# A change to a kernel

A Trainium2 kernel in raw Bass. Each change is traced through the code before it is run; then its result is given, and at the end why.

## The inputs

From the reference program:

~~~python
kernel_name = 'mk_adaln_ffn_d1_seqx_r2_428bd9'
~~~

The reference program's inputs, by name, type and shape:

~~~text
x: float32 [32, 128, 2048]
cond_128: float32 [32, 128]
L0_cond_W0: float32 [128, 128]
L0_cond_b0: float32 [128]
L0_cond_W1: float32 [128, 128]
L0_cond_b1: float32 [128]
L0_cond_W2: float32 [128, 8]
L0_cond_b2: float32 [8]
L0_cond_weight: float32 [8, 128, 128, 1]
L0_cond_bias_k: float32 [8, 128]
L0_ffn_W_base: float32 [2048, 2048]
L0_ffn_b_base: float32 [2048]
L0_ffn_W_router: float32 [8, 2048]
L0_ffn_b_router: float32 [8]
L0_ffn_lora_A: float32 [8, 2048, 16]
L0_ffn_lora_B: float32 [8, 16, 2048]
~~~

## The kernel

This version passes the check below. Parts that the changes do not touch are left out, as marked.

~~~python
import concourse.bass as bass
from concourse import mybir
from contextlib import ExitStack
F32 = mybir.dt.float32
F32R = mybir.dt.float32r
ALU = mybir.AluOpType
ACT = mybir.ActivationFunctionType
AX = mybir.AxisListType
BATCH = 32
CH = 128
HID = 2048
DOUT = 2048
EXP = 8
RANK = 16
KERN = 8
P = 128
ER = EXP * RANK
RT = ER + EXP
HALVES = 2
BANK = 512
BANKS = DOUT // HALVES // BANK
CHUNKS = HID // P
CPP = 2
PIECES = CHUNKS // CPP
# ... lines 25 to 31 stand in the diff
def arrival_order():
# ... lines 33 to 41 stand in the diff
        for i in range(PIECES):
            piece = step * PIECES + i + AHEAD
            if piece < NPIECES:
                order.append(("x", piece))
# ... lines 46 to 58 stand in the diff
              index["x", (BATCH + 2) * PIECES + AHEAD] - (BATCH + 2) * PIECES - AHEAD]
    def at(step, i):
        if isinstance(step, int):
            return index["x", step * PIECES + i]
        return None
    with ExitStack() as ctx:
        def sb(name, shape, dt=F32):
# ... lines 66 to 81 stand in the diff
        kern = sb("kern", [P, KERN, CH])
# ... lines 83 to 93 stand in the diff
        mixb = sb("mixb", [P, BATCH])
        att_bc = sb("att_bc", [P, BATCH * KERN])
        brt_bc = sb("brt_bc", [P, EXP])
        ranked = sb("ranked", [P, 3, 2 * EXP])
        inv_k = sb("inv_k", [P, EXP])
        tau = sb("tau", [P, 1])
        taus = sb("taus", [P, EXP])
# ... lines 101 to 127 stand in the diff
        route_step = sem("route_step")
        hw_ready = sem("hw_ready")
# ... lines 130 to 137 stand in the diff
        fin_step = sem("fin_step")
        final_done = sem("final_done")
        res_in = [sem(f"res_in{q}") for q in range(2)]
        res_biased = sem("res_biased")
        stored = [[sem(f"stored{q}{j}") for j in range(BANKS)] for q in range(2)]
        bias_in = sem("bias_in")
        pack_in = sem("pack_in")
        small_in = sem("small_in")
        kern_in = sem("kern_in")
        const_step = sem("const_step")
        consts = sem("consts")
        c_mm = sem("c_mm")
        c_act = sem("c_act")
        c_dve = sem("c_dve")
        c_step = sem("c_step")
        block = ctx.enter_context(nc.Block())
        MIX_STEPS = KERN + 1
        ROUTE_STEPS = 10
        FORI = (1, BATCH // 2)
        SHORT = (1, BATCH // 2 - 1)
        def arrival(step, i, half):
            if isinstance(step, int):
                return index["x", step * PIECES + i + AHEAD]
            return step * PIECES + (i + AHEAD + behind[half])
        def arrival_slot(i, half):
            return (i + AHEAD + behind[half]) % RAW
        def raw_view(item):
# ... lines 165 to 181 stand in the diff
                if not isinstance(n, int) or n >= RAW:
                    sp.wait_ge(split_done, n - RAW + 1)
                sp.dma_start(dst, src).then_inc(raw_in[slot], 16)
            def load_item(item):
                n = index[item]
# ... lines 187 to 195 stand in the diff
                else:
                    src = x_pieces[(item[1] // PIECES) % BATCH, item[1] % PIECES, :, :]
                load(n, n % RAW, dst, src)
            def load_step(m, par, half):
                step = m * 2 + par
                b = step - half * BATCH
                static = isinstance(m, int)
                for i in range(PIECES):
                    if static:
                        piece = step * PIECES + i + AHEAD
                        if piece < NPIECES:
                            load_item(("x", piece))
                        for item in extras_after(step, i):
                            load_item(item)
                    else:
                        over = (i + AHEAD) // PIECES
# ... lines 212 to 225 stand in the diff
            sp.dma_start(brt_bc[:, :], b_router.partition_broadcast(P)).then_inc(small_in, 16)
# ... lines 227 to 233 stand in the diff
                load_step(k, 0, 0)
                load_step(k, 1, 0)
            load_step(BATCH // 2 - 1, 0, 0)
            load_step(BATCH // 2 - 1, 1, 0)
            load_step(BATCH // 2, 0, 1)
            load_step(BATCH // 2, 1, 1)
            with sp.Fori(*SHORT) as k:
# ... lines 241 to 245 left out
            for q in range(2):
                for j in range(BANKS):
                    sp.wait_ge(stored[q][j], STEPS // 2 * 16)
        @block.gpsimd
        def _(pool):
            nc.gpsimd.memset(ident[:, :], 0.0).then_inc(const_step, 1)
            pool.wait_ge(const_step, 1)
            nc.gpsimd.affine_select(out=ident[:, :], in_=ident[:, :], compare_op=ALU.not_equal, fill=1.0,
                                    base=0, pattern=[[-1, P]], channel_multiplier=1).then_inc(consts, 1)
            nc.gpsimd.memset(ones_r[:, :].bitcast(F32), 1.0).then_inc(consts, 1)
            nc.gpsimd.memset(ranked[:, :, :], 0.0).then_inc(consts, 1)
            for e in range(EXP):
                nc.gpsimd.memset(inv_k[:, e:e + 1], 1.0 / (e + 1)).then_inc(consts, 1)
            def add_bias(pm, q):
                pool.wait_ge(res_in[q], pm * 16 + 16)
                for j in range(BANKS):
                    nc.gpsimd.tensor_tensor(out=res[:, q, j, :], in0=res[:, q, j, :],
                                            in1=bias_bc[:, j * BANK:(j + 1) * BANK], op=ALU.add).then_inc(res_biased, 1)
            for half in range(HALVES):
# ... lines 265 to 267 left out
                pool.dma_start(bias_bc[:, :], b_base[c0:c0 + BANKS * BANK].partition_broadcast(P)).then_inc(bias_in, 16)
                pool.wait_ge(bias_in, 16 * half + 16)
# ... lines 270 to 273 left out
        def _(act):
            def hi_item(item):
                n = index[item]
                src, hi, _ = raw_view(item)
                act.wait_ge(raw_in[n % RAW], (n // RAW + 1) * 16)
                if item[0] == "x" and item[1] >= XSLOTS:
                    act.wait_ge(pieces_used, item[1] - XSLOTS + 1)
                if item[0] == "w" and item[1] == 1:
                    act.wait_ge(pieces_used, (BATCH - 1) * PIECES + item[2] // CPP + 1)
                if item[0] == "b" and item[1] == 1:
                    act.wait_ge(out_done, BATCH * BANKS)
                nc.scalar.activation(hi, src, ACT.Copy).then_inc(hi_done, 1)
            def load_rows(m, par, b, half):
                for j in range(BANKS):
                    if not isinstance(m, int) or m >= 1:
                        act.wait_ge(stored[par][j], m * 16)
                c0 = half * BANKS * BANK
                act.dma_start(res[:, par, :, :].rearrange("p a n -> p (a n)"),
                              x_rows[bass.ds(b, 1), :, c0:c0 + BANKS * BANK].rearrange("a p n -> p (a n)"))\
                   .then_inc(res_in[par], 16)
            def hi_step(m, par, half):
                static = isinstance(m, int)
                step = m * 2 + par
                q = (par + 1) % 2
                pm = m - 1 + par
                prev = step - 1
                phalf = prev // BATCH if static else half
                pb = prev % BATCH if static else prev - half * BATCH
                last = static and step == STEPS
# ... lines 303 to 307 left out
                for i in range(PIECES):
                    if static:
                        piece = step * PIECES + i + AHEAD
                        if piece < NPIECES:
                            hi_item(("x", piece))
                        for item in extras_after(step, i):
                            hi_item(item)
                    else:
                        slot = arrival_slot(i, half)
                        xs = (i + AHEAD) % XSLOTS
                        lap = (i + AHEAD + behind[half]) // RAW + 1
                        act.wait_ge(raw_in[slot], (step * (PIECES // RAW) + lap) * 16)
                        act.wait_ge(pieces_used, step * PIECES + (i + AHEAD - XSLOTS + 1))
                        nc.scalar.activation(x_hi[:, xs, :], raw[:, slot, 0:PW], ACT.Copy).then_inc(hi_done, 1)
                    if i == 0:
                        if static and step == 1:
                            act.wait_ge(wsum_done, 1)
                            nc.scalar.activation(wsum_bc[:, :], ps_o[:, :, :].rearrange("p a n -> p (a n)"), ACT.Copy)\
                              .then_inc(wsum_ready, 1)
# ... lines 327 to 373 stand in the diff
                hi_step(k, 0, 0)
                hi_step(k, 1, 0)
            hi_step(BATCH // 2 - 1, 0, 0)
            hi_step(BATCH // 2 - 1, 1, 0)
            hi_step(BATCH // 2, 0, 1)
            hi_step(BATCH // 2, 1, 1)
            with act.Fori(*SHORT) as k:
# ... lines 381 to 386 left out
        def _(dve):
            def minus(out, a, hi):
                return nc.vector.tensor_tensor(out=out, in0=a, in1=hi.bitcast(F32), op=ALU.subtract)
            def lo_item(item):
                n = index[item]
                src, hi, lo = raw_view(item)
                dve.wait_ge(hi_done, n + 1)
                minus(lo, src, hi).then_inc(split_done, 1)
            def mix_kernels(step, b, par, static):
                base = step * MIX_STEPS
                if not static or step >= 2:
                    dve.wait_ge(out_done, (step - 1) * BANKS)
                for k in range(KERN):
                    coef = att_bc[:, bass.ds(b * KERN + k, 1)]
                    if k == 0:
                        nc.vector.tensor_scalar(mix[:, :], kern[:, k, :], coef, None, ALU.mult).then_inc(mix_step, 1)
                    else:
                        nc.vector.scalar_tensor_tensor(out=mix[:, :], in0=kern[:, k, :], scalar=coef, in1=mix[:, :],
                                                       op0=ALU.mult, op1=ALU.add).then_inc(mix_step, 1)
                    dve.wait_ge(mix_step, base + (k + 1))
# ... lines 407 to 421 stand in the diff
                def then(ins):
                    stage[0] += 1
                    ins.then_inc(route_step, 1)
                    dve.wait_ge(route_step, base + stage[0])
                dve.wait_ge(vmix_done, prev + 1)
# ... lines 427 to 433 stand in the diff
                stage[0] += 1
                mixed(slice(0, ER)).then_inc(route_step, 1)
                dve.wait_ge(consts, 3 + EXP)
                then(nc.vector.max(ranked[:, 0, EXP:2 * EXP], logits))
                for s, (a, o) in zip((1, 2, 4), ((0, 1), (1, 2), (2, 0))):
                    dst = taus[:, :] if s == 4 else ranked[:, o, EXP:2 * EXP]
                    then(nc.vector.tensor_tensor(out=dst, in0=ranked[:, a, EXP:2 * EXP],
                                                 in1=ranked[:, a, EXP - s:2 * EXP - s], op=ALU.add))
                then(nc.vector.scalar_tensor_tensor(out=taus[:, :], in0=taus[:, :], scalar=-1.0, in1=inv_k[:, :],
                                                    op0=ALU.add, op1=ALU.mult))
                then(nc.vector.reduce_max(tau[:, :], taus[:, :], AX.X))
                then(nc.vector.tensor_scalar(wts[:, :], logits, tau[:, 0:1], 0.0, ALU.subtract, ALU.max))
                nc.vector.tensor_tensor(out=hw[:, :].rearrange("p (e r) -> p e r", r=RANK),
# ... lines 447 to 455 stand in the diff
                                               scalar=mixb[:, bass.ds(pb, 1)], in1=ps_o[:, j, :],
                                               op0=ALU.mult, op1=ALU.add).then_inc(fin_step, 1)
                dve.wait_ge(fin_step, prev * BANKS + j + 1)
                dve.wait_ge(res_biased, prev * BANKS + j + 1)
                nc.vector.tensor_tensor(out=res[:, q, j, :], in0=res[:, q, j, :], in1=ps_o[:, j, :], op=ALU.add)\
                  .then_inc(final_done, 1)
            def lo_step(m, par, half):
                static = isinstance(m, int)
                step = m * 2 + par
                q = (par + 1) % 2
                prev = step - 1
                phalf = prev // BATCH if static else half
                pb = prev % BATCH if static else prev - half * BATCH
                for i in range(PIECES):
                    if static:
                        piece = step * PIECES + i + AHEAD
                        if piece < NPIECES:
                            lo_item(("x", piece))
                        for item in extras_after(step, i):
                            lo_item(item)
                    else:
                        slot = arrival_slot(i, half)
                        xs = (i + AHEAD) % XSLOTS
# ... lines 479 to 508 stand in the diff
                      .then_inc(c_step, 1)
                    dve.wait_ge(c_step, 1)
# ... lines 511 to 542 stand in the diff
                lo_step(k, 1, 0)
            lo_step(BATCH // 2 - 1, 0, 0)
            lo_step(BATCH // 2 - 1, 1, 0)
            lo_step(BATCH // 2, 0, 1)
            lo_step(BATCH // 2, 1, 1)
            with dve.Fori(*SHORT) as k:
# ... lines 549 to 552 left out
            lo_step(BATCH, 0, 1)
        @block.tensor
        def _(pe):
            mm = nc.tensor.matmul
            def chunk(c, par, half):
# ... lines 558 to 588 stand in the diff
                    pe.wait_ge(wsum_ready, 1)
                if j == 0:
                    pe.wait_ge(mix_split, prev + 1)
# ... lines 592 to 602 stand in the diff
                step = m * 2 + par
                q = (par + 1) % 2
                prev = step - 1
                phalf = prev // BATCH if static else half
                has_prev = not static or step > 0
                has_base = not static or step < STEPS
                for i in range(PIECES):
                    if has_base:
# ... lines 611 to 630 stand in the diff
                        attention(i)
# ... lines 632 to 680 stand in the diff
                mm_step(k + BATCH // 2, 0, 1)
                mm_step(k + BATCH // 2, 1, 1)
            mm_step(BATCH, 0, 1)
def kernel(**inputs):
    import numpy as np
    import concourse.bacc as bacc
    from concourse.bass_utils import run_bass_kernel_spmd
# ... lines 688 to 698 stand in the diff
        "weight": a["L0_cond_weight"][..., 0].transpose(2, 0, 1),
        "bias_k": a["L0_cond_bias_k"],
        "b2": a["L0_cond_b2"],
        "cond_pack": np.concatenate([a["cond_128"].T, a["L0_cond_W0"], a["L0_cond_W1"], a["L0_cond_W2"],
                                     a["L0_cond_b0"][:, None], a["L0_cond_b1"][:, None]], axis=1),
# ... lines 704 to 706 left out
    for name, v in laid.items():
        v = np.ascontiguousarray(v)
        arrays[f"in_{name}"] = v
        args.append(nc.dram_tensor(f"in_{name}", v.shape, mybir.dt.from_np(v.dtype), kind="ExternalInput").ap())
    args.append(nc.dram_tensor("out_0", (BATCH, CH, DOUT), F32, kind="ExternalOutput").ap())
    args.append(nc.dram_tensor("hwt_spill", (BATCH, P, 2 * P), F32, kind="Internal").ap())
    build(nc, *args)
    r = run_bass_kernel_spmd(nc, [arrays], core_ids=[0])
    return r.results[0]["out_0"]
~~~

## The check

Each version is built for the chip and then run in the instruction-level simulator with its race detector on. The run must end, and the outputs must be finite and agree with the reference within bounds. A version can fail by a data race, a semaphore race, a deadlock, NaN or inf, wrong values, a read of memory that it has not written, or a refusal by the build. The simulator fills memory that was never written with NaN and refuses most reads of bytes that still belong to an earlier tile. The race detector takes semaphore waits and drains, with what follows from them, as order. Queue order serves between TensorE's matmuls and transposes, except in the row-tile case below; on another engine it does not order a compute instruction's write after an earlier compute instruction's read, whatever the distance. It also counts as data races, when nothing orders them, two engines on one PSUM bank and 32-partition quadrant, reads included; two matmuls from different row tiles of one tiling mode into one bank and quadrant; and two Pool instructions in which different Q7 cores both read or both write the same 16 partitions, the cores being counted from each operand's start partition. A wait on an engine's compute instruction covers its earlier compute instructions. Most reads of SBUF or PSUM bytes last written under another tensor's name are refused, padding included.

## Change 1, to the kernel above

~~~diff
--- before.py
+++ after.py
@@ -25,7 +25,13 @@
 PW = CPP * CH
 XSLOTS = 4
 RAW = 4
-RT_CH = 4
+WR = BANKS * BANK + RT
+TILES = 2
+WIDE = [WR // TILES, BANKS * BANK // TILES]
+SEGS = [[(0, 388), (388, 776), (776, WR)], [(0, BANK), (BANK, 2 * BANK)]]
+VCOL = BANKS * BANK
+VBANK = len(SEGS[0]) - 1
+SEG_TOTAL = [0, BATCH * len(SEGS[0])]
 AHEAD = 3
 STEPS = HALVES * BATCH
 NPIECES = STEPS * PIECES
@@ -33,9 +39,7 @@
     order = []
     for i in range(PIECES):
         order.append(("x", i))
-        if i % (RT_CH // CPP) == 0:
-            order.append(("rt", i * CPP // RT_CH))
-        order += [("w", 0, c, j) for c in range(CPP * i, CPP * i + CPP) for j in range(BANKS)]
+        order += [("w", 0, c, j) for c in range(CPP * i, CPP * i + CPP) for j in range(TILES)]
     order += [("x", PIECES + i) for i in range(AHEAD)]
     order += [("b", 0, j) for j in range(BANKS)]
     for step in range(1, STEPS):
@@ -46,13 +50,14 @@
             order += extras_after(step, i)
     return order
 def extras_after(step, i):
-    late = (step - (BATCH - 1)) * PIECES + i - 1
-    if 0 <= late < PIECES:
-        return [("w", 1, c, j) for c in range(CPP * late, CPP * late + CPP) for j in range(BANKS)]
-    if step == BATCH + 1 and i == 0:
+    slot = (step - (BATCH - 1)) * PIECES + i - 1
+    if 0 <= slot < 2 * PIECES:
+        chunks = range(min(slot * 5 // 4, CHUNKS), min((slot + 1) * 5 // 4, CHUNKS))
+        return [("w", 1, c, j) for c in chunks for j in range(TILES)]
+    if step == BATCH + 1 and i == 1:
         return [("b", 1, j) for j in range(BANKS)]
     return []
-def build(nc, x_pieces, x_rows, w_tiles, rt_tiles, lora_b, b_base, b_router, weight, bias_k, b2, cond_pack, out, spill):
+def build(nc, x_pieces, x_rows, w_tiles0, w_tiles1, lora_b, b_base, b_router, weight, bias_k, b2, cond_pack, out, spill):
     order = arrival_order()
     index = {item: n for n, item in enumerate(order)}
     behind = [index["x", 2 * PIECES] - 2 * PIECES,
@@ -66,16 +71,15 @@
             return ctx.enter_context(nc.sbuf_tensor(name, shape, dt))
         def sem(name):
             return ctx.enter_context(nc.semaphore(name))
-        w_hi = sb("w_hi", [P, CHUNKS, BANKS * BANK], F32R)
-        w_lo = sb("w_lo", [P, CHUNKS, BANKS * BANK], F32R)
-        rt_hl = sb("rt_hl", [P, CHUNKS, 2 * RT], F32R)
+        w_hi = sb("w_hi", [P, CHUNKS, WR], F32R)
+        w_lo = sb("w_lo", [P, CHUNKS, WR], F32R)
         b_hi = sb("b_hi", [ER, BANKS * BANK], F32R)
         b_lo = sb("b_lo", [ER, BANKS * BANK], F32R)
-        raw = sb("raw", [P, RAW, RT_CH * RT])
+        raw = sb("raw", [P, RAW, WIDE[0]])
         x_hi = sb("x_hi", [P, XSLOTS, PW], F32R)
         x_lo = sb("x_lo", [P, XSLOTS, PW], F32R)
-        u_hi = sb("u_hi", [P, BANK], F32R)
-        u_lo = sb("u_lo", [P, BANK], F32R)
+        uv_hi = sb("uv_hi", [P, WR], F32R)
+        uv_lo = sb("uv_lo", [P, WR], F32R)
         res = sb("res", [P, 2, BANKS, BANK])
         wsum_bc = sb("wsum_bc", [P, BANKS * BANK])
         bias_bc = sb("bias_bc", [P, BANKS * BANK])
@@ -83,11 +87,9 @@
         mix = sb("mix", [P, CH])
         mix_hi = sb("mix_hi", [P, 2, CH], F32R)
         mix_lo = sb("mix_lo", [P, 2, CH], F32R)
-        v_sb = sb("v_sb", [P, RT])
-        v_hl = sb("v_hl", [P, 2, RT], F32R)
         low = sb("low", [P, RT])
         hw = sb("hw", [P, ER])
-        hwt_hl = sb("hwt_hl", [P, 2, 2, P], F32R)
+        hwt_hl = sb("hwt_hl", [P, 2, P], F32R)
         ident = sb("ident", [P, P])
         ones_r = sb("ones_r", [P, P], F32R)
         rt_sum = sb("rt_sum", [P, RT])
@@ -101,27 +103,28 @@
         wts = sb("wts", [P, EXP])
         CP_W0, CP_W1, CP_W2 = BATCH, BATCH + P, BATCH + 2 * P
         CP_B0 = CP_W2 + KERN
-        pack = sb("pack", [P, CP_B0 + 2])
-        hid = sb("hid", [P, 2, BATCH])
-        lg = sb("lg", [BATCH, KERN])
-        lgs = sb("lgs", [BATCH, 2])
-        b2_bc = sb("b2_bc", [BATCH, KERN])
-        att_t = sb("att_t", [KERN, BATCH])
-        att_d = sb("att_d", [KERN, BATCH, KERN])
-        bk = sb("bk", [KERN, CH])
-        ps_u = ctx.enter_context(nc.psum_tensor("ps_u", [P, 2, BANKS, BANK], F32))
+        spare = [0]
+        def early(rows, cols):
+            spare[0] += cols
+            return wsum_bc[0:rows, spare[0] - cols:spare[0]]
+        pack = early(P, CP_B0 + 2)
+        hid = early(P, 2 * BATCH).rearrange("p (a n) -> p a n", a=2)
+        lg = early(BATCH, KERN)
+        lgs = early(BATCH, 2)
+        b2_bc = early(BATCH, KERN)
+        att_t = early(KERN, BATCH)
+        att_d = early(KERN, BATCH * KERN).rearrange("k (b n) -> k b n", n=KERN)
+        bk = early(KERN, CH)
+        ps_u = ctx.enter_context(nc.psum_tensor("ps_u", [P, 2, len(SEGS[0]), BANK], F32))
         ps_o = ctx.enter_context(nc.psum_tensor("ps_o", [P, BANKS, BANK], F32))
-        ps_v = ctx.enter_context(nc.psum_tensor("ps_v", [P, 2, BANK], F32))
-        VAGG = 2 * RT
+        HWT = 2 * P
         raw_in = [sem(f"raw_in{s}") for s in range(RAW)]
         hi_done = sem("hi_done")
         split_done = sem("split_done")
         pieces_used = sem("pieces_used")
         wsum_done = sem("wsum_done")
         wsum_ready = sem("wsum_ready")
-        rtsum_step = sem("rtsum_step")
-        v_step = sem("v_step")
-        v_ready = sem("v_ready")
+        rtsum_ready = sem("rtsum_ready")
         vmix_done = sem("vmix_done")
         uhi_done = sem("uhi_done")
         u_split = sem("u_split")
@@ -130,8 +133,8 @@
         hwt_done = sem("hwt_done")
         hwt_hi_done = sem("hwt_hi_done")
         hwt_split = sem("hwt_split")
-        hwt_loaded = [sem(f"hwt_loaded{q}") for q in range(2)]
-        spilled = [sem(f"spilled{q}") for q in range(2)]
+        hwt_loaded = sem("hwt_loaded")
+        spilled = sem("spilled")
         mix_step = sem("mix_step")
         mix_split = sem("mix_split")
         out_done = sem("out_done")
@@ -165,17 +168,16 @@
             kind = item[0]
             s = index[item] % RAW
             if kind == "w":
-                _, _, c, j = item
-                cols = slice(j * BANK, (j + 1) * BANK)
-                return raw[:, s, 0:BANK], w_hi[:, c, cols], w_lo[:, c, cols]
-            if kind == "rt":
-                cs = slice(item[1] * RT_CH, (item[1] + 1) * RT_CH)
-                return (raw[:, s, :].rearrange("p (c n) -> p c n", n=RT), rt_hl[:, cs, 0:RT], rt_hl[:, cs, RT:2 * RT])
+                _, half, c, j = item
+                cols = slice(j * WIDE[half], (j + 1) * WIDE[half])
+                return raw[:, s, 0:WIDE[half]], w_hi[:, c, cols], w_lo[:, c, cols]
             if kind == "b":
                 cols = slice(item[2] * BANK, (item[2] + 1) * BANK)
                 return raw[:, s, 0:BANK], b_hi[:, cols], b_lo[:, cols]
             q = item[1] % XSLOTS
             return raw[:, s, 0:PW], x_hi[:, q, :], x_lo[:, q, :]
+        def uv_before(step, half):
+            return (step - half * BATCH) * len(SEGS[half]) + SEG_TOTAL[half]
         @block.sync
         def _(sp):
             def load(n, slot, dst, src):
@@ -187,9 +189,7 @@
                 kind = item[0]
                 dst = raw_view(item)[0]
                 if kind == "w":
-                    src = w_tiles[item[1], item[2], item[3], :, :]
-                elif kind == "rt":
-                    src = rt_tiles[item[1], :, :].rearrange("p (c n) -> p c n", n=RT)
+                    src = (w_tiles0, w_tiles1)[item[1]][item[2], item[3], :, :]
                 elif kind == "b":
                     c0 = (item[1] * BANKS + item[2]) * BANK
                     src = lora_b[:, c0:c0 + BANK]
@@ -212,14 +212,12 @@
                         slot = arrival_slot(i, half)
                         src = x_pieces[bass.ds(b + over, 1), (i + AHEAD) % PIECES, :, :]
                         load(arrival(step, i, half), slot, raw[:, slot, 0:PW], src.rearrange("a p n -> p (a n)"))
-                    if i == 4 and (not static or step - 1 >= BATCH) and half == 1:
-                        q = (par + 1) % 2
-                        pm = m - 1 + par
-                        sp.wait_ge(out_done, step * 2 - 2 * BANKS + 0)
-                        sp.wait_ge(spilled[q], BATCH // 2 * 16)
+                    if i == 3 and half == 1 and (not static or step - 1 >= BATCH):
+                        sp.wait_ge(out_done, step * BANKS - BANKS)
+                        sp.wait_ge(spilled, BATCH * 16)
                         pb = step - 1 - BATCH
-                        sp.dma_start(hwt_hl[:, q, :, :].rearrange("p a n -> p (a n)").bitcast(F32),
-                                     spill[bass.ds(pb, 1), :, :].rearrange("a p n -> p (a n)")).then_inc(hwt_loaded[q], 16)
+                        sp.dma_start(hwt_hl[:, :, :].rearrange("p a n -> p (a n)").bitcast(F32),
+                                     spill[bass.ds(pb, 1), :, :].rearrange("a p n -> p (a n)")).then_inc(hwt_loaded, 16)
             sp.dma_start(pack[:, :], cond_pack).then_inc(pack_in, 16)
             sp.dma_start(b2_bc[:, :], b2.partition_broadcast(BATCH)).then_inc(small_in, 16)
             sp.dma_start(bk[:, :], bias_k).then_inc(small_in, 16)
@@ -227,7 +225,7 @@
             first = order[:index["x", PIECES + AHEAD]]
             for n, item in enumerate(first):
                 load_item(item)
-                if n == 20:
+                if n == 8:
                     sp.dma_start(kern[:, :, :], weight).then_inc(kern_in, 16)
             load_step(0, 1, 0)
             with sp.Fori(*SHORT) as k:
@@ -327,47 +325,43 @@
                         act.wait_ge(pieces_used, step * PIECES)
                         if not static or prev >= 1:
                             act.wait_ge(out_done, prev * BANKS)
-                        nc.scalar.activation(u_hi[:, :], ps_u[:, q, 0, :], ACT.Copy).then_inc(uhi_done, 1)
+                        for s in reversed(range(len(SEGS[phalf]))):
+                            a, z = SEGS[phalf][s]
+                            nc.scalar.activation(uv_hi[:, a:z], ps_u[:, q, s, 0:z - a], ACT.Copy).then_inc(uhi_done, 1)
                     if i == 1 and (not static or prev >= 1):
                         p2 = prev - 1
                         store(1, par, p2 % BATCH if static else p2 - half * BATCH, p2 // BATCH if static else half, prev * BANKS)
                     if i == 3 and phalf == 0:
                         act.wait_ge(hwt_done, prev + 1)
-                        if not static or pm >= 1:
-                            act.wait_ge(spilled[q], pm * 16)
-                        nc.scalar.activation(hwt_hl[:, q, 0, :], ps_v[:, q, 0:P], ACT.Copy).then_inc(hwt_hi_done, 1)
+                        if not static or prev >= 1:
+                            act.wait_ge(spilled, prev * 16)
+                        nc.scalar.activation(hwt_hl[:, 0, :], ps_u[:, q, VBANK, HWT:HWT + P], ACT.Copy).then_inc(hwt_hi_done, 1)
                     if i == 4 and not last:
                         load_rows(m, par, step % BATCH if static else step - half * BATCH, half)
                     if i == 4 and static and step == BATCH + 1:
                         act.wait_ge(wsum_done, 2)
                         act.wait_ge(final_done, BATCH * BANKS)
-                        nc.scalar.activation(wsum_bc[:, :], ps_v[:, :, :].rearrange("p a n -> p (a n)"), ACT.Copy)\
-                          .then_inc(wsum_ready, 1)
-                    if i == 5:
-                        act.wait_ge(out_done, prev * BANKS + 1)
-                        nc.scalar.activation(u_hi[:, :], ps_u[:, q, 1, :], ACT.Copy).then_inc(uhi_done, 1)
-                        if phalf == 0:
-                            act.wait_ge(hwt_split, prev + 1)
-                            act.dma_start(spill[bass.ds(pb, 1), :, :].rearrange("a p n -> p (a n)"),
-                                          hwt_hl[:, q, :, :].rearrange("p a n -> p (a n)").bitcast(F32)).then_inc(spilled[q], 16)
+                        for j in range(BANKS):
+                            nc.scalar.activation(wsum_bc[:, j * BANK:(j + 1) * BANK], ps_u[:, j, VBANK, :], ACT.Copy)\
+                              .then_inc(wsum_ready, 1)
+                    if i == 5 and phalf == 0:
+                        act.wait_ge(hwt_split, prev + 1)
+                        act.dma_start(spill[bass.ds(pb, 1), :, :].rearrange("a p n -> p (a n)"),
+                                      hwt_hl[:, :, :].rearrange("p a n -> p (a n)").bitcast(F32)).then_inc(spilled, 16)
                     if i == 7:
                         store(0, q, pb, phalf, prev * BANKS + 1)
                         if last:
                             store(1, q, pb, phalf, prev * BANKS + 2)
             first = order[:index["x", PIECES + AHEAD]]
-            for item in first:
-                hi_item(item)
-                if item == ("w", 0, 2 * CPP + 1, 1):
-                    act.wait_ge(c_mm, 1)
-                    nc.scalar.activation(hid[:, 0, :], ps_u[:, 1, 0, 0:BATCH], ACT.Gelu,
-                                         bias=pack[:, CP_B0:CP_B0 + 1]).then_inc(c_act, 1)
-                if item == ("w", 0, 3 * CPP + 1, 1):
-                    act.wait_ge(c_mm, 2)
-                    nc.scalar.activation(hid[:, 1, :], ps_u[:, 1, 0, 0:BATCH], ACT.Gelu,
-                                         bias=pack[:, CP_B0 + 1:CP_B0 + 2]).then_inc(c_act, 1)
-                if item == ("w", 0, 4 * CPP + 1, 1):
+            for n, item in enumerate(first):
+                if n < 2:
+                    act.wait_ge(c_mm, n + 1)
+                    nc.scalar.activation(hid[:, n, :], ps_u[:, 1, 0, 0:BATCH], ACT.Gelu,
+                                         bias=pack[:, CP_B0 + n:CP_B0 + n + 1]).then_inc(c_act, 1)
+                if n == 3:
                     act.wait_ge(c_dve, 1)
                     nc.scalar.activation(lg[:, :], lg[:, :], ACT.Exp).then_inc(c_act, 1)
+                hi_item(item)
             load_rows(0, 0, 0, 0)
             hi_step(0, 1, 0)
             with act.Fori(*SHORT) as k:
@@ -407,15 +401,6 @@
                 nc.vector.tensor_copy(mix_hi[:, par, :], mix[:, :]).then_inc(mix_step, 1)
                 dve.wait_ge(mix_step, base + MIX_STEPS)
                 minus(mix_lo[:, par, :], mix[:, :], mix_hi[:, par, :]).then_inc(mix_split, 1)
-            def split_v(prev, q):
-                base = prev * 3
-                nc.vector.tensor_copy(v_sb[:, :], ps_v[:, q, RT:2 * RT]).then_inc(v_step, 1)
-                dve.wait_ge(v_step, base + 1)
-                nc.vector.tensor_tensor(out=v_sb[:, :], in0=ps_v[:, q, 0:RT], in1=v_sb[:, :], op=ALU.add).then_inc(v_step, 1)
-                dve.wait_ge(v_step, base + 2)
-                nc.vector.tensor_copy(v_hl[:, 0, :], v_sb[:, :]).then_inc(v_step, 1)
-                dve.wait_ge(v_step, base + 3)
-                minus(v_hl[:, 1, :], v_sb[:, :], v_hl[:, 0, :]).then_inc(v_ready, 1)
             def route(prev, pb, q):
                 base = prev * ROUTE_STEPS
                 stage = [0]
@@ -427,7 +412,7 @@
                 def mixed(cols):
                     return nc.vector.scalar_tensor_tensor(
                         out=low[:, cols], in0=rt_sum[:, cols], scalar=mixb[:, bass.ds(pb, 1)],
-                        in1=ps_v[:, q, VAGG + cols.start:VAGG + cols.stop], op0=ALU.mult, op1=ALU.add)
+                        in1=ps_u[:, q, VBANK, cols], op0=ALU.mult, op1=ALU.add)
                 logits = low[:, ER:RT]
                 then(mixed(slice(ER, RT)))
                 then(nc.vector.tensor_tensor(out=logits, in0=logits, in1=brt_bc[:, :], op=ALU.add))
@@ -447,9 +432,11 @@
                                         in0=low[:, 0:ER].rearrange("p (e r) -> p e r", r=RANK),
                                         in1=wts[:, :].unsqueeze(2).broadcast_to([P, EXP, RANK]), op=ALU.mult)\
                   .then_inc(hw_ready, 1)
-            def split_u(j, q, prev):
-                dve.wait_ge(uhi_done, prev * BANKS + j + 1)
-                minus(u_lo[:, :], ps_u[:, q, j, :], u_hi[:, :]).then_inc(u_split, 1)
+            def split_uv(s, q, prev, phalf):
+                segs = SEGS[phalf]
+                dve.wait_ge(uhi_done, uv_before(prev, phalf) + (len(segs) - s))
+                a, z = segs[s]
+                minus(uv_lo[:, a:z], ps_u[:, q, s, 0:z - a], uv_hi[:, a:z]).then_inc(u_split, 1)
             def finish(j, q, prev, pb):
                 dve.wait_ge(out_done, prev * BANKS + j + 1)
                 nc.vector.scalar_tensor_tensor(out=ps_o[:, j, :], in0=wsum_bc[:, j * BANK:(j + 1) * BANK],
@@ -479,30 +466,25 @@
                         dve.wait_ge(hi_done, step * PIECES + (i + AHEAD + behind[half] + 1))
                         minus(x_lo[:, xs, :], raw[:, slot, 0:PW], x_hi[:, xs, :]).then_inc(split_done, 1)
                     if i == 0:
-                        if phalf == 0:
-                            dve.wait_ge(pieces_used, step * PIECES)
-                            split_v(prev, q)
-                        split_u(0, q, prev)
+                        for s in reversed(range(len(SEGS[phalf]))):
+                            split_uv(s, q, prev, phalf)
                     if i == 1 and phalf == 0:
                         route(prev, pb, q)
                     if i == 2 and not (static and step == STEPS):
                         mix_kernels(step, step % BATCH if static else step - half * BATCH, par, static)
                     if i == 3 and phalf == 0:
                         dve.wait_ge(hwt_hi_done, prev + 1)
-                        minus(hwt_hl[:, q, 1, :], ps_v[:, q, 0:P], hwt_hl[:, q, 0, :]).then_inc(hwt_split, 1)
+                        minus(hwt_hl[:, 1, :], ps_u[:, q, VBANK, HWT:HWT + P], hwt_hl[:, 0, :]).then_inc(hwt_split, 1)
                     if i == 5:
-                        split_u(1, q, prev)
                         if static and step == 1:
                             dve.wait_ge(wsum_ready, 1)
                         if static and step == BATCH + 1:
-                            dve.wait_ge(wsum_ready, 2)
+                            dve.wait_ge(wsum_ready, 1 + BANKS)
                         finish(0, q, prev, pb)
                     if i == 7:
                         finish(1, q, prev, pb)
-            first = order[:index["x", PIECES + AHEAD]]
-            for item in first:
-                lo_item(item)
-                if item == ("w", 0, 4 * CPP + 1, 1):
+            def attention(n):
+                if n == 1:
                     dve.wait_ge(c_mm, 3)
                     dve.wait_ge(small_in, 48)
                     nc.vector.tensor_tensor(out=lg[:, :], in0=ps_u[0:BATCH, 1, 0, 0:KERN], in1=b2_bc[:, :], op=ALU.add)\
@@ -511,32 +493,35 @@
                     nc.vector.reduce_max(lgs[:, 0:1], lg[:, :], AX.X).then_inc(c_step, 1)
                     dve.wait_ge(c_step, 2)
                     nc.vector.tensor_scalar(lg[:, :], lg[:, :], lgs[:, 0:1], None, ALU.subtract).then_inc(c_dve, 1)
-                if item == ("w", 0, 5 * CPP + 1, 1):
+                if n == 4:
                     dve.wait_ge(c_act, 3)
                     nc.vector.reduce_sum(lgs[:, 0:1], lg[:, :], AX.X).then_inc(c_step, 1)
                     dve.wait_ge(c_step, 3)
                     nc.vector.reciprocal(lgs[:, 1:2], lgs[:, 0:1]).then_inc(c_step, 1)
                     dve.wait_ge(c_step, 4)
                     nc.vector.tensor_scalar(lg[:, :], lg[:, :], lgs[:, 1:2], None, ALU.mult).then_inc(c_dve, 1)
-            dve.wait_ge(c_mm, 4)
-            nc.vector.tensor_copy(att_t[:, :], ps_u[0:KERN, 1, 0, 0:BATCH]).then_inc(c_step, 1)
-            dve.wait_ge(c_step, 5)
-            nc.vector.tensor_tensor(out=att_d[:, :, :], in0=att_t[:, :].unsqueeze(2).broadcast_to([KERN, BATCH, KERN]),
-                                    in1=ident[0:KERN, 0:KERN].unsqueeze(1).broadcast_to([KERN, BATCH, KERN]),
-                                    op=ALU.mult).then_inc(c_dve, 1)
-            dve.wait_ge(c_mm, 5)
-            nc.vector.tensor_copy(att_bc[:, :], ps_u[:, 1, 0, 0:BATCH * KERN]).then_inc(c_step, 1)
-            nc.vector.tensor_copy(mixb[:, :], ps_u[:, 1, 1, 0:BATCH]).then_inc(c_dve, 1)
-            dve.wait_ge(c_step, 6)
-            dve.wait_ge(c_dve, 4)
-            dve.wait_ge(kern_in, 16)
-            mix_kernels(0, 0, 0, True)
+                if n == 12:
+                    dve.wait_ge(c_mm, 4)
+                    nc.vector.tensor_copy(att_t[:, :], ps_u[0:KERN, 1, 0, 0:BATCH]).then_inc(c_step, 1)
+                    dve.wait_ge(c_step, 5)
+                    nc.vector.tensor_tensor(out=att_d[:, :, :], in0=att_t[:, :].unsqueeze(2).broadcast_to([KERN, BATCH, KERN]),
+                                            in1=ident[0:KERN, 0:KERN].unsqueeze(1).broadcast_to([KERN, BATCH, KERN]),
+                                            op=ALU.mult).then_inc(c_dve, 1)
+                if n == 22:
+                    dve.wait_ge(c_mm, 5)
+                    nc.vector.tensor_copy(att_bc[:, :], ps_u[:, 1, 0, 0:BATCH * KERN]).then_inc(c_step, 1)
+                    nc.vector.tensor_copy(mixb[:, :], ps_u[:, 1, 1, 0:BATCH]).then_inc(c_dve, 1)
+                    dve.wait_ge(c_step, 6)
+                    dve.wait_ge(c_dve, 4)
+                    dve.wait_ge(kern_in, 16)
+                    mix_kernels(0, 0, 0, True)
+            first = order[:index["x", PIECES + AHEAD]]
+            for n, item in enumerate(first):
+                lo_item(item)
+                attention(n)
             dve.wait_ge(wsum_done, 1)
-            nc.vector.tensor_copy(rt_sum[:, :], ps_v[:, 1, RT:2 * RT]).then_inc(rtsum_step, 1)
-            dve.wait_ge(rtsum_step, 1)
-            nc.vector.tensor_tensor(out=rt_sum[:, :], in0=ps_v[:, 1, 0:RT], in1=rt_sum[:, :], op=ALU.add)\
-              .then_inc(rtsum_step, 1)
-            dve.wait_ge(rtsum_step, 2)
+            nc.vector.tensor_copy(rt_sum[:, :], ps_u[:, 1, VBANK, 0:RT]).then_inc(rtsum_ready, 1)
+            dve.wait_ge(rtsum_ready, 1)
             lo_step(0, 1, 0)
             with dve.Fori(*SHORT) as k:
                 lo_step(k, 0, 0)
@@ -558,31 +543,25 @@
                 xs, xc = (c // CPP) % XSLOTS, slice(c % CPP * CH, (c % CPP + 1) * CH)
                 hi, lo = x_hi[:, xs, xc], x_lo[:, xs, xc]
                 first, last = c == 0, c == CHUNKS - 1
-                for j in range(BANKS):
-                    mm(ps_u[:, par, j, :], hi, w_hi[:, c, j * BANK:(j + 1) * BANK], start=first, stop=False)
-                for j in range(BANKS):
-                    mm(ps_u[:, par, j, :], hi, w_lo[:, c, j * BANK:(j + 1) * BANK], start=False, stop=False)
-                if half == 0:
-                    mm(ps_v[:, par, 0:2 * RT], hi, rt_hl[:, c, :], start=first, stop=False, skip_group_check=True)
-                    mm(ps_v[:, par, RT:2 * RT], lo, rt_hl[:, c, 0:RT], start=False, stop=last, skip_group_check=True)
-                for j in range(BANKS):
-                    ins = mm(ps_u[:, par, j, :], lo, w_hi[:, c, j * BANK:(j + 1) * BANK], start=False, stop=last)
+                for n, (a_part, w_part) in enumerate(((hi, w_hi), (hi, w_lo), (lo, w_hi))):
+                    for s, (a, z) in enumerate(SEGS[half]):
+                        ins = mm(ps_u[:, par, s, 0:z - a], a_part, w_part[:, c, a:z],
+                                 start=first and n == 0, stop=last and n == 2)
                 return ins
             def split_product(dst, a_hi, a_lo, b_hi_, b_lo_, start, stop):
                 mm(dst, a_hi, b_hi_, start=start, stop=False)
                 mm(dst, a_hi, b_lo_, start=False, stop=False)
                 return mm(dst, a_lo, b_hi_, start=False, stop=stop)
-            def col_sums(dst, c, first, last):
-                for j in range(BANKS):
-                    mm(dst[:, j, :], ones_r[:, :], w_hi[:, c, j * BANK:(j + 1) * BANK], start=first, stop=False)
-                    ins = mm(dst[:, j, :], ones_r[:, :], w_lo[:, c, j * BANK:(j + 1) * BANK], start=False, stop=last)
-                return ins
+            def col_sums(dst, c, a, z):
+                mm(dst, ones_r[:, :], w_hi[:, c, a:z], start=(c == 0), stop=False)
+                return mm(dst, ones_r[:, :], w_lo[:, c, a:z], start=False, stop=(c == CHUNKS - 1))
             def out_bank(j, m, par, static, step, phalf):
                 q = (par + 1) % 2
                 pm = m - 1 + par
                 prev = step - 1
                 cols = slice(j * BANK, (j + 1) * BANK)
-                pe.wait_ge(u_split, prev * BANKS + j + 1)
+                if j == 0:
+                    pe.wait_ge(u_split, uv_before(prev, phalf) + len(SEGS[phalf]))
                 if not static or prev >= 1:
                     pe.wait_ge(final_done, (prev - 1) * BANKS + j + 1)
                 if static and prev == 0 and j == 0:
@@ -592,11 +571,11 @@
                     if phalf == 0:
                         pe.wait_ge(hwt_split, prev + 1)
                     else:
-                        pe.wait_ge(hwt_loaded[q], (pm - BATCH // 2 + 1) * 16)
+                        pe.wait_ge(hwt_loaded, (prev - BATCH + 1) * 16)
                 if static and prev % BATCH == 0:
                     pe.wait_ge(split_done, index["b", prev // BATCH, j] + 1)
-                split_product(ps_o[:, j, :], mix_hi[:, q, :], mix_lo[:, q, :], u_hi[:, :], u_lo[:, :], True, False)
-                split_product(ps_o[:, j, :], hwt_hl[:, q, 0, :], hwt_hl[:, q, 1, :], b_hi[:, cols], b_lo[:, cols],
+                split_product(ps_o[:, j, :], mix_hi[:, q, :], mix_lo[:, q, :], uv_hi[:, cols], uv_lo[:, cols], True, False)
+                split_product(ps_o[:, j, :], hwt_hl[:, 0, :], hwt_hl[:, 1, :], b_hi[:, cols], b_lo[:, cols],
                               False, True).then_inc(out_done, 1)
             def mm_step(m, par, half):
                 static = isinstance(m, int)
@@ -611,20 +590,22 @@
                         if static:
                             pe.wait_ge(split_done, index["x", step * PIECES + i] + 1)
                         else:
-                            pe.wait_ge(split_done, step * PIECES + (i + behind_at(half, i) + 1))
+                            pe.wait_ge(split_done, step * PIECES + (i + behind[half] + 1))
                         for c in range(i * CPP, i * CPP + CPP):
                             if static and step % BATCH == 0:
-                                pe.wait_ge(split_done, index["w", half, c, BANKS - 1] + 1)
+                                pe.wait_ge(split_done, index["w", half, c, TILES - 1] + 1)
                             ins = chunk(c, par, half)
                             if static and step == 0:
-                                ins2 = col_sums(ps_o, c, c == 0, c == CHUNKS - 1)
-                                ins2 = mm(ps_v[:, 1, 0:2 * RT], ones_r[:, :], rt_hl[:, c, :], start=(c == 0), stop=(c == CHUNKS - 1))
+                                for j in range(BANKS):
+                                    col_sums(ps_o[:, j, :], c, j * BANK, (j + 1) * BANK)
+                                ins2 = col_sums(ps_u[:, 1, VBANK, 0:RT], c, VCOL, WR)
                                 if c == CHUNKS - 1:
                                     ins2.then_inc(wsum_done, 1)
                         ins.then_inc(pieces_used, 1)
                     if static and step == BATCH + 1 and i < CHUNKS // 4:
                         for c in range(4 * i, 4 * i + 4):
-                            ins2 = col_sums(ps_v, c, c == 0, c == CHUNKS - 1)
+                            for j in range(BANKS):
+                                ins2 = col_sums(ps_u[:, j, VBANK, :], c, j * BANK, (j + 1) * BANK)
                         if i == CHUNKS // 4 - 1:
                             ins2.then_inc(wsum_done, 1)
                     if static and step == 0:
@@ -632,49 +613,44 @@
                     if not has_prev:
                         continue
                     if i == 0 and phalf == 0:
-                        pe.wait_ge(v_ready, prev + 1)
+                        pe.wait_ge(u_split, uv_before(prev, 0) + 1)
                         pe.wait_ge(mix_split, prev + 1)
-                        split_product(ps_v[:, q, VAGG:VAGG + RT], mix_hi[:, q, :], mix_lo[:, q, :], v_hl[:, 0, :], v_hl[:, 1, :],
-                                      True, True).then_inc(vmix_done, 1)
+                        split_product(ps_u[:, q, VBANK, 0:RT], mix_hi[:, q, :], mix_lo[:, q, :],
+                                      uv_hi[:, VCOL:WR], uv_lo[:, VCOL:WR], True, True).then_inc(vmix_done, 1)
                     if i == 2 and phalf == 0:
                         pe.wait_ge(hw_ready, prev + 1)
-                        nc.tensor.transpose(ps_v[:, q, 0:P], hw[:, :], ident[:, :]).then_inc(hwt_done, 1)
+                        nc.tensor.transpose(ps_u[:, q, VBANK, HWT:HWT + P], hw[:, :], ident[:, :]).then_inc(hwt_done, 1)
                     if i == 4:
                         out_bank(0, m, par, static, step, phalf)
                     if i == 6:
                         out_bank(1, m, par, static, step, phalf)
-            def behind_at(half, i):
-                return behind[half]
+            small = ps_u[:, 1, 0, :]
             def attention(i):
-                small = ps_u[:, 1, 0, :]
                 if i == 0:
-                    pe.wait_ge(pack_in, 16)
-                    mm(small[:, 0:BATCH], pack[:, CP_W0:CP_W1], pack[:, 0:BATCH], start=True, stop=True).then_inc(c_mm, 1)
-                if i == 3:
-                    pe.wait_ge(c_act, 1)
-                    mm(small[:, 0:BATCH], pack[:, CP_W1:CP_W2], hid[:, 0, :], start=True, stop=True).then_inc(c_mm, 1)
-                if i == 4:
-                    pe.wait_ge(c_act, 2)
-                    mm(small[0:BATCH, 0:KERN], hid[:, 1, :], pack[:, CP_W2:CP_B0], start=True, stop=True).then_inc(c_mm, 1)
-                if i == 6:
                     pe.wait_ge(c_dve, 2)
-                    pe.wait_ge(consts, 3 + EXP)
                     nc.tensor.transpose(small[0:KERN, 0:BATCH], lg[:, :], ident[0:BATCH, 0:BATCH]).then_inc(c_mm, 1)
-                if i == 7:
+                if i == 2:
                     pe.wait_ge(c_dve, 3)
-                    pe.wait_ge(small_in, 48)
                     mm(ps_u[:, 1, 1, 0:BATCH], bk[:, :], att_t[:, :], start=True, stop=True)
                     mm(small[:, 0:BATCH * KERN], ones_r[0:KERN, :].bitcast(F32), att_d[:, :, :].rearrange("k b n -> k (b n)"),
                        start=True, stop=True).then_inc(c_mm, 1)
+            pe.wait_ge(pack_in, 16)
+            mm(small[:, 0:BATCH], pack[:, CP_W0:CP_W1], pack[:, 0:BATCH], start=True, stop=True).then_inc(c_mm, 1)
+            pe.wait_ge(c_act, 1)
+            mm(small[:, 0:BATCH], pack[:, CP_W1:CP_W2], hid[:, 0, :], start=True, stop=True).then_inc(c_mm, 1)
+            pe.wait_ge(c_act, 2)
+            mm(small[0:BATCH, 0:KERN], hid[:, 1, :], pack[:, CP_W2:CP_B0], start=True, stop=True).then_inc(c_mm, 1)
             pe.wait_ge(consts, 3 + EXP)
             mm_step(0, 0, 0)
             pe.wait_ge(c_dve, 4)
             pe.wait_ge(c_step, 6)
-            pe.wait_ge(rtsum_step, 2)
+            pe.wait_ge(rtsum_ready, 1)
             mm_step(0, 1, 0)
-            with pe.Fori(*FORI) as k:
+            with pe.Fori(*SHORT) as k:
                 mm_step(k, 0, 0)
                 mm_step(k, 1, 0)
+            mm_step(BATCH // 2 - 1, 0, 0)
+            mm_step(BATCH // 2 - 1, 1, 0)
             mm_step(BATCH // 2, 0, 1)
             mm_step(BATCH // 2, 1, 1)
             with pe.Fori(*FORI) as k:
@@ -688,11 +664,14 @@
     a = {k: np.asarray(v) for k, v in inputs.items()}
     x = a["x"]
     low = np.concatenate([a["L0_ffn_lora_A"].transpose(1, 0, 2).reshape(HID, ER), a["L0_ffn_W_router"].T], axis=1)
+    w_t = a["L0_ffn_W_base"].T
+    def tiled(m):
+        return m.reshape(CHUNKS, P, TILES, -1).transpose(0, 2, 1, 3)
     laid = {
         "x_pieces": x.reshape(BATCH, CH, PIECES, CPP, P).transpose(0, 2, 4, 3, 1).reshape(BATCH, PIECES, P, PW),
         "x_rows": x,
-        "w_tiles": a["L0_ffn_W_base"].reshape(HALVES, BANKS, BANK, CHUNKS, P).transpose(0, 3, 1, 4, 2),
-        "rt_tiles": low.reshape(CHUNKS // RT_CH, RT_CH, P, RT).transpose(0, 2, 1, 3).reshape(CHUNKS // RT_CH, P, RT_CH * RT),
+        "w_tiles0": tiled(np.concatenate([w_t[:, :DOUT // 2], low], axis=1)),
+        "w_tiles1": tiled(w_t[:, DOUT // 2:]),
         "lora_b": a["L0_ffn_lora_B"].reshape(ER, DOUT),
         "b_base": a["L0_ffn_b_base"],
         "b_router": a["L0_ffn_b_router"],
~~~

### Trace

1. The diff in order.
- Constants: WR=1160, WIDE=[580,512], SEGS of three or two segments, VBANK=2, SEG_TOTAL=[0,96].
- Arrival order: "rt" items vanish, and half-1 weights spread over slots 0..15 of steps 31 to 33.
- SBUF: w_hi/w_lo widen, uv_hi/uv_lo replace u and v, hwt_hl is single, attention scratch lies in wsum_bc.
- PSUM: ps_u has six banks, ps_v is gone.
- Semaphores: rtsum_ready, one hwt_loaded, one spilled.
- SP: new sources, kern load at n==8, hwt reload at i==3.
- Act: segment copies, new spill and wsum reads, attention at n 0, 1, 3.
- DVE: split_uv, attention at n 1, 4, 12, 22.
- PE: chunk, col_sums, out_bank, vmix, attention, SHORT loop plus static steps 30 and 31.
- Host: w_tiles0 and w_tiles1.

2. Space, per partition. w_hi and w_lo: 2·16·1160·4 = 148480 bytes, against 131072+17408 = 148480 before. raw grows 8704 to 9280 (+576). uv grows 4096 to 9280 (+5184). v_sb and v_hl give back 1632, hwt_hl 1024. The scratch gives back 1192+256+32+8+32+128+1024+512 = 3184. The net is −80 bytes. PSUM is 6+2 = 8 banks, which fits. Scratch columns: 298+64+8+2+8+32+256+128 = 796, inside 1024.

3. Host layout. `reshape(CHUNKS, P, TILES, -1).transpose(0, 2, 1, 3)` gives [16,2,128,580] and [16,2,128,512]. raw_view puts tile j at j·580 or j·512. Router and lora columns land at 1024:1160, equal to VCOL:WR. The argument order matches `build`.

4. Startup: does it deadlock? PE's first product makes c_mm 1. Act at n=0 makes c_act 1, PE makes c_mm 2, Act at n=1 makes c_act 2, and PE makes c_mm 3. DVE n=1 gives c_dve 1, Act n=3 gives c_act 3, DVE n=4 gives c_dve 2. PE piece 0 needs items 0..4, then `attention(0)` gives c_mm 4, which DVE awaits at n=12. PE piece 2 needs items 10..14. DVE makes c_dve 3 before splitting 13 and 14, and n=22 awaits c_mm 5, sent after piece 2. The kern load follows item 8, needing split_done 5. No cycle.

5. Startup memory. Can Act overwrite scratch still in use when it writes wsum_bc in step 1? It waits wsum_done 1, from PE's last chunk. PE had waited c_act 2 (pack bias reads) and c_dve 3 (lg, lgs, b2, att_t and att_d work), and its own scratch reads precede. Act's Exp reaches PE through c_act 3 and c_dve 2. The DMAs come through pack_in and small_in 48. All bytes carry the name wsum_bc. ident and ones_r are covered by `pe.wait_ge(consts, 3 + EXP)`, and DVE inherits that through c_mm 4.

6. Bank [1,0] is shared by the small products. Each rewrite waits for its reader: c_act 1, c_act 2, c_dve 2, c_dve 3. rt sums go to [1,2], mixb to [1,1]. Step 1 overwrites these after `c_dve` 4, `c_step` 6 and `rtsum_ready` 1. Clear.

7. Segment counts. uv_before(0,0)=0; Act copies s=2,1,0, and DVE waits uhi_done 1,2,3. prev=31: 93, then 94..96. prev=32: 96, then 97 and 98. prev=63: 31·2+96=158, ending at 160. PE's vmix waits the first u_split, covering 776:1160, which contains 1024:1160; out_bank(0) waits all of them. The counts agree at both loop boundaries, since phalf is static in steps 32 and 33.

8. Does vmix hit a bank still being read? It writes [q,2,0:136]. DVE's split of s=2 follows Act's copy, and PE waits for that split. Act and DVE then work in banks 1 and 0, DVE always behind uhi_done. Route reads after vmix_done, and the transpose to 256:384 waits hw_ready. Act then reads after hwt_done, DVE after hwt_hi_done. Chunks write the other parity, whose consumers ended through hwt_split and u_split waited in the previous step. The Trainium skill's PSUM page makes first_mm clear a whole bank per quadrant; each segment has its own bank, so no open partial sum is lost.

9. Rewriting uv_hi: Act waits out_done prev·2, so all output products of prev−1 have read it. uv_lo follows through uhi_done. The removed wait on `out_done, prev * BANKS + 1` guarded only the second u copy into the shared buffer, which no longer exists.

10. Single hwt_hl. Act's write at i=3 has out_done prev·2 behind it from i=0 and waits spilled prev·16. For prev=1 that is 16, for prev=31 it is 496. The next spill starts only after that, so one is in flight. DVE's old reads reach Act through hwt_split and PE. In half 1, step 33 waits out_done 64 and spilled 512, and PE waits hwt_loaded 16. Step 34 waits out_done 66, which follows PE's wait for 16, so loads do not share the count in flight.

11. Does the i==3 reload block SP in a cycle? At step 33 it needs both output products of step 32, whose last is at i=6. Pieces up to 266 are already loaded by the end of step 32, and 267 loads before the wait. PE can finish step 32.

12. Half-1 weights. Slot s covers chunks s·5//4 up to (s+1)·5//4. Slot 0, step 31 i=1: chunk 0, needing pieces_used 249. Slot 3: chunks 3 and 4, needing 250 and 251. Slot 7, step 32 i=0: chunks 8 and 9, needing 253. Slot 12, step 32 i=5: chunk 15, needing 256. Slots 13 to 15 are empty. PE in step 32 needs chunk 1 at i=0, 9 at i=4, 13 at i=6 and 15 at i=7, arriving at step 31 i=2, then step 32 i=0, 4 and 5. DVE's finish(0) at i=5 needs PE only through i=4. The `lora_b` items at step 33 i=1 wait out_done 64, and PE first uses them at i=4.

13. Piece positions: behind[0]=34, behind[1]=68. Dynamic half 0 ends at step 29, before any extras; static steps 30..33 use `index`. Step 34's first piece, 272, loads at step 33 i=5, after all extras, so 68 holds.

14. Second column sums. PE in step 33 writes [0,2] and [1,2]. The last reader of [1,2] is the hwt subtraction in step 32, covered by hwt_split 32. Half-1 chunks use banks 0 and 1 only. Act reads after wsum_done 2 and final_done 64, raising wsum_ready to 3, and DVE waits 1+BANKS=3.

15. No suspicion survives. The riskiest new access is Act's wsum_bc write over the attention scratch, closed by `act.wait_ge(wsum_done, 1)` with the chain of step 5; next is the single hwt_hl, closed by `spilled, prev * 16`. The forecast is that the run ends with correct values; what is left is a builder check or a missed edge.

Verdict before the run: it passes the check (chance of passing: 87 in 100).

### Result

The version passed the check.

## Why change 1 passed

A near version failed with a data race:

~~~text
RaceCondition: Single-core race (core 0)
READ(x_hi) without proper synchronization with prior op WRITE(x_hi) which is Activation instruction #545, but this READ is only synchronized with Activation instructions through #544.
Prior Instruction I-1140 : ACT Activation wait:S[pieces_used]>=252 out=[dt.float32r@x_hi_set+768:[[1024, 128], [1, 256]]] in=[dt.float32@raw_set+1740:[[2320, 128], [1, 256]], 0, 1, 0] func=ActivationFunctionType.Copy  update:S[hi_done]++1
[cut]
~~~

From that version to this one:

~~~diff
--- before.py
+++ after.py
@@ -342,6 +342,7 @@
                         act.wait_ge(wsum_done, 2)
                         act.wait_ge(final_done, BATCH * BANKS)
-                        nc.scalar.activation(wsum_bc[:, :].rearrange("p (a n) -> p a n", n=BANK), ps_u[:, :, VBANK, :], ACT.Copy)\
-                          .then_inc(wsum_ready, 1)
+                        for j in range(BANKS):
+                            nc.scalar.activation(wsum_bc[:, j * BANK:(j + 1) * BANK], ps_u[:, j, VBANK, :], ACT.Copy)\
+                              .then_inc(wsum_ready, 1)
                     if i == 5 and phalf == 0:
                         act.wait_ge(hwt_split, prev + 1)
@@ -479,5 +480,5 @@
                             dve.wait_ge(wsum_ready, 1)
                         if static and step == BATCH + 1:
-                            dve.wait_ge(wsum_ready, 2)
+                            dve.wait_ge(wsum_ready, 1 + BANKS)
                         finish(0, q, prev, pb)
                     if i == 7:
@@ -590,5 +591,5 @@
                             pe.wait_ge(split_done, index["x", step * PIECES + i] + 1)
                         else:
-                            pe.wait_ge(split_done, step * PIECES + (i + behind_at(half, i) + 1))
+                            pe.wait_ge(split_done, step * PIECES + (i + behind[half] + 1))
                         for c in range(i * CPP, i * CPP + CPP):
                             if static and step % BATCH == 0:
@@ -624,6 +625,4 @@
                     if i == 6:
                         out_bank(1, m, par, static, step, phalf)
-            def behind_at(half, i):
-                return behind[half]
             small = ps_u[:, 1, 0, :]
             def attention(i):
@@ -648,7 +647,9 @@
             pe.wait_ge(rtsum_ready, 1)
             mm_step(0, 1, 0)
-            with pe.Fori(*FORI) as k:
+            with pe.Fori(*SHORT) as k:
                 mm_step(k, 0, 0)
                 mm_step(k, 1, 0)
+            mm_step(BATCH // 2 - 1, 0, 0)
+            mm_step(BATCH // 2 - 1, 1, 0)
             mm_step(BATCH // 2, 0, 1)
             mm_step(BATCH // 2, 1, 1)
~~~

The weak place is PE's wait for each x piece in step 31. The half-1 weights start after piece 252, so `behind[0]` = 34 falls short afterwards. `with pe.Fori(*SHORT) as k:` stops at step 29, and static steps 30 and 31 wait by `index["x", step * PIECES + i] + 1`.

The near version used `FORI`. For piece 255 it waited for 248 + 7 + 34 + 1 = 290. Chunks 0, 1 and 2 put six items ahead, so the right value is 296. The message's write waits `pieces_used` >= 252 and starts at column 768: piece 255, slot 3. The reader is cut; likely PE's chunk matmul at i=7.

Pieces 253 and 254 were also under-waited, but PE's `hwt_split` wait at i=4 covers DVE's i=3, which follows both splits. Act #545 is next after #544, likely the hwt copy. The starting kernel had `FORI` too; there `split_u(1, q, prev)` at DVE's i=5, awaited at PE's i=6, covered piece 255. This change moved that split to i=0. The deciding rule, in the stated check and the message, is that a read on one engine needs a wait covering another engine's write. The other near-version edits do not explain this message.

The trace in hindsight. The forecast was right. Step 13 decided it: "Dynamic half 0 ends at step 29, before any extras; static steps 30..33 use `index`." Recounted, that holds, as do 34, 68, the space sum of −80 bytes and the segment counts. Step 9 treats the removed `out_done` wait and leaves unsaid that the moved `u_split` had also ordered piece 255; step 15 ranks the scratch overlay and `hwt_hl` as riskiest, not this wait. The pass settles, for the checker, the doubt over a builder refusal or a missed edge; the chip was not run.

To carry over. When a change moves or merges a semaphore increment and a loop waits by a constant arrival offset, recount that wait in every trip where other items enter the order, since the moved increment may have been covering a short wait.
